# A change to a kernel

A Trainium2 kernel in Tile. Each change is traced through the code before it is run; then its result is given, and at the end why.

## The inputs

From the reference program:

~~~python
kernel_name = 'mk_seq_postln_d1_jaxref_r8_9871b7'
_drawn_inputs = setup_inputs
def setup_inputs(seed: int=0):
    np.random.seed(seed)
    _w = jnp.asarray
    def _L0_attn_setup():
        import jax, jax.numpy as jnp
        import numpy as np
        N_LAYER = 12
        N_HEAD = 16
        N_EMBD = 128
        key = jax.random.key(seed)
        k0, k1, k2 = jax.random.split(key, 3)
        B, T, C = (4, 256, N_EMBD)
        inputs_embeds = jax.random.normal(k0, (B, T, C), dtype=jnp.float32)
        Wqkv = jax.random.normal(k1, (N_LAYER, 3 * C, C), dtype=jnp.float32) * 0.0002
        bqkv = jnp.zeros((N_LAYER, 3 * C), dtype=jnp.float32)
        Wproj = jax.random.normal(k2, (N_LAYER, C, C), dtype=jnp.float32) * 0.0002
        bproj = jnp.zeros((N_LAYER, C), dtype=jnp.float32)
        return {'inputs_embeds': inputs_embeds, 'Wqkv': Wqkv, 'bqkv': bqkv, 'Wproj': Wproj, 'bproj': bproj}
    _L0_attn_in = _L0_attn_setup()
    def _L0_ffn_setup():
        import jax, jax.numpy as jnp
        import numpy as np
        DIM = 128
        HIDDEN = 384
        SCALE = 1.0 / 127.0
        def _dequant(w_int, dtype):
            return w_int.astype(dtype) * jnp.asarray(SCALE, dtype)
        key = jax.random.key(seed)
        k_x, k_g, k_u, k_d = jax.random.split(key, 4)
        x = jax.random.normal(k_x, (4, 256, DIM), dtype=jnp.float32)
        w_gate = jax.random.randint(k_g, (HIDDEN, DIM), -127, 128, dtype=jnp.int32)
        w_up = jax.random.randint(k_u, (HIDDEN, DIM), -127, 128, dtype=jnp.int32)
        w_down = jax.random.randint(k_d, (DIM, HIDDEN), -127, 128, dtype=jnp.int32)
        return {'x': x, 'w_gate': w_gate, 'w_up': w_up, 'w_down': w_down}
    _L0_ffn_in = _L0_ffn_setup()
    _d = {'L0_attn_inputs_embeds': _L0_attn_in['inputs_embeds'], 'L0_attn_Wqkv': _L0_attn_in['Wqkv'], 'L0_attn_bqkv': _L0_attn_in['bqkv'], 'L0_attn_Wproj': _L0_attn_in['Wproj'], 'L0_attn_bproj': _L0_attn_in['bproj'], 'L0_ffn_w_gate': _L0_ffn_in['w_gate'], 'L0_ffn_w_up': _L0_ffn_in['w_up'], 'L0_ffn_w_down': _L0_ffn_in['w_down']}
    _x0 = _d['L0_attn_inputs_embeds']
    _d['L0_attn_inputs_embeds'] = jax.random.normal(jax.random.fold_in(jax.random.key(seed), 1), (16, 256, 128), dtype=_x0.dtype)
    del _x0
    return _d
def setup_inputs(seed=0):
    import zlib
    import numpy as np
    out = dict(_drawn_inputs(seed))
    spreads = {'L0_attn_bqkv': (0.0, 0.8), 'L0_attn_bproj': (0.0, 0.1)}
    factors = {'L0_attn_Wqkv': 8.0, 'L0_attn_Wproj': 8.0}
    for name, (base, spread) in spreads.items():
        noise = np.random.default_rng([zlib.crc32(name.encode()), seed]).standard_normal(out[name].shape)
        drawn = base * np.exp(spread * noise) if base else spread * noise
        out[name] = jnp.asarray(drawn.astype(out[name].dtype))
    for name, factor in factors.items():
        out[name] = (out[name] * factor).astype(out[name].dtype)
    return out
~~~

## The kernel

This version passes the check below.

~~~python
import math
from contextlib import ExitStack
import concourse.bass as bass
import concourse.tile as tile
from concourse import mybir
from concourse.masks import make_identity
from concourse._compat import with_exitstack
F32 = mybir.dt.float32
F32R = mybir.dt.float32r
BF16 = mybir.dt.bfloat16
I32 = mybir.dt.int32
AF = mybir.ActivationFunctionType
ALU = mybir.AluOpType
AX = mybir.AxisListType
PSUM = bass.MemoryType.PSUM
L = 12
B = 16
T = 256
C = 128
H = 16
D = C // H
NH = 3
PB = 2
NP = B // PB
W = C + 2
QSCALE = 1.0 / 127.0
EPS = 1e-5
WSLOTS = 3
RAW = 3
NB = 2
N = PB * T
K = N // 128
WARM = 20
FOFF = -0.5
FSTEP = 0.225
LSTEP = 0.1
WLEAD = 0.6
TAILW = 0.00015
WINDOW = 30
PE, ACT, DVE, POOL, SP = "pe", "act", "dve", "pool", "sp"
AFTER = {PE: 270, ACT: 160, DVE: 200, POOL: 180, SP: 2000}
TO_PE = 300
class Val:
    def __init__(self, kind=None):
        self.kind, self.slot = kind, None
        self.writers, self.readers, self.ops, self.left = [], [], [], 0
class Op:
    def __init__(self, n, costs, emit, prio):
        self.n, self.costs, self.emit, self.prio = n, costs, emit, prio
        self.end = self.engine = None
        self.deps, self.users, self.vals = set(), [], []
class Plan:
    def __init__(self, slots):
        self.slots, self.ops = slots, []
    def op(self, costs, emit, reads=(), writes=(), prio=0.0):
        o = Op(len(self.ops), costs, emit, prio)
        for v in reads:
            o.deps.update(v.writers)
        for v in writes:
            o.deps.update(v.writers, v.readers)
            v.writers, v.readers = [o], []
        for v in reads:
            if v not in writes:
                v.readers.append(o)
        o.vals = list(dict.fromkeys([*reads, *writes]))
        for v in o.vals:
            if v.kind:
                v.left += 1
                v.ops.append(o)
        for d in o.deps:
            d.users.append(o)
        self.ops.append(o)
    def run(self):
        free = dict.fromkeys(AFTER, 0.0)
        slots = {k: [(0.0, i) for i in range(n)] for k, n in self.slots.items()}
        left = {o: len(o.deps) for o in self.ops}
        for o in reversed(self.ops):
            o.tail = min(o.costs.values()) + 300 + max((u.tail for u in o.users), default=0)
        ready = [o for o in self.ops if not left[o]]
        takes = lambda o: [v for v in o.vals if v.kind and v.slot is None]
        while ready:
            found = []
            for o in ready:
                if any(not slots[v.kind] for v in takes(o)):
                    continue
                held = max((min(slots[v.kind])[0] for v in takes(o)), default=0.0)
                best = None
                for e, c in o.costs.items():
                    t = max(free[e], held)
                    for d in o.deps:
                        wait = TO_PE if e == PE and d.engine in (ACT, DVE, POOL) else 30 if d.engine == e == PE else AFTER[d.engine]
                        t = max(t, d.end + wait)
                    if best is None or t + c < best[1]:
                        best = (t, t + c, e)
                found.append((best, o))
            assert found, "no slot is free"
            first = min(b[0] for b, _ in found)
            (_, end, e), o = min(((b, o) for b, o in found if b[0] <= first + WINDOW), key=lambda x: (x[1].prio - TAILW * x[1].tail, -x[1].tail, x[1].n))
            o.engine, o.end = e, end
            free[e] = end
            ready.remove(o)
            for v in takes(o):
                s = min(slots[v.kind])
                slots[v.kind].remove(s)
                v.slot = s[1]
            o.emit(e)
            for v in o.vals:
                if v.kind:
                    v.left -= 1
                    if not v.left:
                        slots[v.kind].append((max(x.end for x in v.ops) + 200, v.slot))
            for u in o.users:
                left[u] -= 1
                if not left[u]:
                    ready.append(u)
        assert all(o.end is not None for o in self.ops)
        self.span = max(free.values())
def mm32(n=C):
    return 4 * max(n, 96) / 2.4 + 5
def mmr(n):
    return max(107, n / 2.4 + 3)
def act(n, sbuf=False, pointers=0):
    return (94 if sbuf else 51) + 93 * pointers + n / 1.2
def dve(n, fast=False):
    return 69 + n / (1.92 if fast else 0.96)
def pool(n):
    return 147 + 2.1 * n
def flat(t):
    return t.rearrange("p a b -> p (a b)")
@with_exitstack
def linear_attention_ffn_kernel(ctx: ExitStack, tc: tile.TileContext, x, xt, wall, wq0, bias, wg, wu, wd, out):
    nc = tc.nc
    sb = ctx.enter_context(tc.tile_pool(name="sb", bufs=1))
    ps = ctx.enter_context(tc.tile_pool(name="ps", bufs=1, space=PSUM))
    new = lambda name, shape, dt=F32: sb.tile([128, *shape], dt, name=name)
    plan = Plan({"bank": 8, "raw": RAW, "weights": WSLOTS, "parts": WSLOTS})
    banks = [ps.tile([128, 512], F32, name=f"bank{i}") for i in range(8)]
    bank = lambda v: banks[v.slot]
    def copy(e, dst, src):
        if e == ACT:
            nc.scalar.copy(dst, src)
        else:
            (nc.vector if e == DVE else nc.gpsimd).tensor_copy(dst, src)
    def sub(e, dst, a, b):
        (nc.vector if e == DVE else nc.gpsimd).tensor_tensor(dst, a, b, ALU.subtract)
    def mul(e, dst, a, b):
        (nc.vector if e == DVE else nc.gpsimd).tensor_tensor(dst, a, b, ALU.mult)
    zero = new("zero", [128], BF16)
    nc.vector.memset(zero, 0.0)
    for _ in range(WARM):
        nc.tensor.matmul(banks[7][:, :128], zero, zero, start=True, stop=True)
    tst = new("tst", [B, W])
    nc.gpsimd.memset(tst[:, :, C:], 0.0)
    ident = new("ident", [128])
    make_identity(nc, ident)
    nc.vector.tensor_copy(tst[:, :, 0:C], ident.unsqueeze(1).to_broadcast([128, B, C]))
    mhalf = new("mhalf", [K])
    nc.gpsimd.memset(mhalf, -0.5)
    nc.scalar.activation(new("warm", [1]), mhalf[:, 0:1], AF.Silu)
    mask = new("mask", [128])
    nc.gpsimd.memset(mask, 1.0 / math.sqrt(D))
    m3 = mask.rearrange("p (h d) -> p h d", d=D)
    nc.gpsimd.affine_select(m3, m3, pattern=[[-D, H], [0, D]], compare_op=ALU.is_ge, fill=0.0, base=0, channel_multiplier=1)
    nc.gpsimd.affine_select(m3, m3, pattern=[[D, H], [0, D]], compare_op=ALU.is_ge, fill=0.0, base=D - 1, channel_multiplier=-1)
    center = new("center", [128])
    nc.gpsimd.tensor_scalar(center, ident, 1.0, -1.0 / C, ALU.mult, ALU.add)
    centerb = new("centerb", [128], BF16)
    nc.vector.tensor_copy(centerb, center)
    ones = sb.tile([3, C], BF16, name="ones")
    nc.gpsimd.memset(ones, 1.0)
    xts = [new(f"xt{p}", [PB * T]) for p in range(NP)]
    vx = [Val() for _ in range(NP)]
    bcol = new("bcol", [L, 4])
    wq0s = new("wq0s", [C])
    vbias, vwq0 = Val(), Val()
    def load(dst, src, vs, prio, kb=256):
        plan.op({SP: kb * 5}, lambda e: nc.sync.dma_start(dst, src), [], vs, prio)
    qgvs = [new(f"qgv{p}", [PB * W + PB * C]) for p in range(NP)]
    xtoks = [t.rearrange("p (k c) -> p k c", c=C + 1) for t in qgvs]
    vq, vgv = [Val() for _ in range(NP)], [Val() for _ in range(NP)]
    for p in range(NP):
        nc.gpsimd.memset(xtoks[p][:, :, C:], 1.0)
        load(xtoks[p][:, :, 0:C], x[p * 512 : (p + 1) * 512, :].rearrange("(k p) c -> p k c", p=128), [vq[p], vgv[p]], -9 + 0.01 * p)
        load(xts[p], xt[:, p * PB * T : (p + 1) * PB * T], [vx[p]], 2 + 0.01 * p)
    load(bcol, bias, [vbias], -8.995, 20)
    load(wq0s, wq0, [vwq0], -8.98, 60)
    wraw = [new(f"wraw{i}", [4 * C]) for i in range(RAW)]
    whl = [new(f"whl{i}", [2, 4 * C], F32R) for i in range(WSLOTS)]
    wb = [new(f"wb{i}", [3, 2 * C], BF16) for i in range(WSLOTS)]
    wres = [new(f"wres{i}", [2 * C]) for i in range(2)]
    vres = [Val(), Val()]
    wts = []
    def prep_weights(l):
        raw, hl, parts = Val("raw"), Val("weights"), Val("parts")
        wts.append((raw, hl, parts))
        prio = l - WLEAD if l else -9
        plan.op({SP: 1300}, lambda e: nc.sync.dma_start(wraw[raw.slot], wall[l]), [], [raw], prio)
        if l == 0:
            prio = 0
        a = 3 * C if l == 0 else 0
        n = 4 * C - a
        plan.op({ACT: act(n, True), DVE: dve(n, True)}, lambda e: copy(e, whl[hl.slot][:, 0, a:], wraw[raw.slot][:, a:]), [raw], [hl], prio)
        plan.op({POOL: pool(n)}, lambda e: sub(e, whl[hl.slot][:, 1, a:], wraw[raw.slot][:, a:], whl[hl.slot][:, 0, a:].bitcast(F32)), [raw], [hl], prio)
        if l == 0:
            return
        src = lambda: wraw[raw.slot][:, C : 3 * C]
        part = lambda i: wb[parts.slot][:, i]
        n, r1, r2 = 2 * C, wres[0], wres[1]
        copies, subs = {ACT: act(n, True)}, {POOL: pool(n)}
        plan.op(copies, lambda e: copy(e, part(0), src()), [raw], [parts], prio)
        plan.op(subs, lambda e: sub(e, r1, src(), part(0)), [raw, parts], [vres[0]], prio)
        plan.op(copies, lambda e: copy(e, part(1), r1), [vres[0]], [parts], prio)
        plan.op(subs, lambda e: sub(e, r2, r1, part(1)), [parts, vres[0]], [vres[1]], prio)
        plan.op(copies, lambda e: copy(e, part(2), r2), [vres[1]], [parts], prio)
    thl = [new(f"thl{p}", [2, PB, W], F32R) for p in range(NP)]
    means = new("means", [B])
    g0 = [new(f"g0_{p}", [PB, C]) for p in range(NP)]
    kvs = [new(f"kv{p}", [PB, 2, C]) for p in range(NP)]
    qss = [t[:, : PB * W].rearrange("p (a b) -> p a b", b=W) for t in qgvs]
    gvs = [t[:, PB * W :].rearrange("p (a b) -> p a b", b=C) for t in qgvs]
    yhl = [new(f"yhl{p}", [2, PB * W], F32R) for p in range(NP)]
    named = lambda: [Val() for _ in range(NP)]
    vt, vc, vhi, vlo, vm, vg0, vkv, vyh, vyl = (named() for _ in range(9))
    nmeans, tmeans = new("nmeans", [B]), new("tmeans", [B])
    def prologue(p, prio):
        bs = slice(p * PB, (p + 1) * PB)
        pg, pt = Val("bank"), Val("bank")
        N = C + 1
        def gram(e):
            for b in range(PB):
                for k in range(2):
                    xk = xtoks[p][:, 2 * b + k, :]
                    nc.tensor.matmul(bank(pg)[:, b * N : (b + 1) * N], xk[:, 0:C], xk, start=(k == 0), stop=(k == 1))
        plan.op({PE: 4 * mm32(N)}, gram, [vq[p], vgv[p]], [pg], prio)
        vn = Val()
        sums = lambda: bank(pg)[:, : PB * N].rearrange("p (b n) -> p b n", n=N)[:, :, C]
        plan.op({DVE: 75}, lambda e: nc.vector.tensor_scalar(means[:, bs], sums(), 1.0 / T, None, ALU.mult), [pg], [vm[p]], prio)
        plan.op({DVE: 75}, lambda e: nc.vector.tensor_scalar(tmeans[:, bs], sums(), -1.0, None, ALU.mult), [pg], [vn], prio)
        plan.op({DVE: 75}, lambda e: nc.vector.tensor_copy(tst[:, bs, C], means[:, bs]), [vm[p]], [vc[p]], prio)
        def rows(e):
            for b in range(PB):
                nc.tensor.transpose(bank(pt)[:, b * C : (b + 1) * C], means[:, p * PB + b : p * PB + b + 1].to_broadcast([128, 128]), ident)
        plan.op({PE: 2 * 109}, rows, [vm[p]], [pt], prio)
        mrow = kvs[p].rearrange("p a b c -> p (a b) c")
        plan.op({ACT: act(256), DVE: dve(256)}, lambda e: copy(e, flat(mrow[:, 0:PB, :]), bank(pt)[:, : PB * C]), [pt], [vkv[p]], prio)
        def less_mean(e):
            for b in range(PB):
                nc.vector.scalar_tensor_tensor(
                    g0[p][:, b, :], mrow[:, b, :], tmeans[:, p * PB + b : p * PB + b + 1], bank(pg)[:, b * N : b * N + C], ALU.mult, ALU.add)
        plan.op({DVE: 2 * (dve(C) + 61)}, less_mean, [vkv[p], vn, pg], [vg0[p]], prio)
    def center_tokens(p, prio):
        bs = slice(p * PB, (p + 1) * PB)
        x3 = xts[p].rearrange("p (b t) -> p b t", t=T)
        vn = Val()
        plan.op({POOL: 150}, lambda e: nc.gpsimd.tensor_scalar(nmeans[:, bs], means[:, bs], -1.0, 0.0, ALU.mult, ALU.add), [vm[p]], [vn], prio)
        for b in range(PB):
            plan.op({ACT: act(T, True, 1)}, lambda e, b=b: nc.scalar.activation(
                x3[:, b, :], x3[:, b, :], AF.Identity, bias=nmeans[:, p * PB + b : p * PB + b + 1]), [vn], [vx[p]], prio)
    kb, vb, vbb, qc = new("kb", [B]), new("vb", [B]), new("vbb", [B, 32]), new("qc", [B])
    vkb, vvb, vvc, vqc = (Val() for _ in range(4))
    cs, cr, csum = new("cs", [3, B], BF16), [new(f"cr{i}", [B]) for i in range(2)], new("csum", [2, B])
    vcs, vcr = Val(), Val()
    def offsets(l, prio):
        raw, _, parts = wts[l]
        pc = Val("bank")
        c = tst[:, :, C]
        step = lambda cost, f, reads, writes: plan.op({DVE: cost}, f, reads, writes, prio)
        if l == 0:
            def mm(e):
                for s in range(3):
                    nc.tensor.matmul(bank(pc)[:, s * B : (s + 1) * B], wraw[raw.slot][:, s * C : (s + 1) * C], c, start=True, stop=True)
            plan.op({PE: 3 * 214}, mm, [raw, *vc], [pc], prio)
            src = lambda s: bank(pc)[:, s * B : (s + 1) * B]
            step(133, lambda e: nc.vector.tensor_scalar(qc, src(0), bcol[:, 0, 0:1], None, ALU.add), [pc, vbias], [vqc])
            k, v, sums = (lambda: src(1)), (lambda: src(2)), pc
        else:
            step(75, lambda e: nc.vector.tensor_copy(cs[:, 2], c), vc, [vcs])
            step(75, lambda e: nc.vector.tensor_tensor(cr[0], c, cs[:, 2], ALU.subtract), [*vc, vcs], [vcr])
            step(75, lambda e: nc.vector.tensor_copy(cs[:, 1], cr[0]), [vcr], [vcs])
            step(75, lambda e: nc.vector.tensor_tensor(cr[1], cr[0], cs[:, 1], ALU.subtract), [vcs], [vcr])
            step(75, lambda e: nc.vector.tensor_copy(cs[:, 0], cr[1]), [vcr], [vcs])
            def mm(e):
                for s in range(2):
                    for i in range(3):
                        nc.tensor.matmul(bank(pc)[:, s * 3 * B : (s * 3 + 3 - i) * B], wb[parts.slot][:, i, s * C : (s + 1) * C], flat(cs[:, i:, :]), start=(i == 0), stop=(i == 2))
            plan.op({PE: 6 * 27}, mm, [parts, vcs], [pc], prio)
            sums = Val()
            step(dve(6 * B), lambda e: nc.vector.tensor_reduce(
                csum, bank(pc)[:, : 6 * B].rearrange("p (s i b) -> p s b i", i=3, b=B), AX.X, ALU.add), [pc], [sums])
            k, v = (lambda: csum[:, 0]), (lambda: csum[:, 1])
        step(133, lambda e: nc.vector.tensor_scalar(vb, v(), bcol[:, l, 2:3], None, ALU.add), [sums, vbias], [vvc])
        step(133, lambda e: nc.vector.tensor_scalar(kb, k(), bcol[:, l, 1:2], float(T), ALU.add, ALU.mult), [sums, vbias], [vkb])
        step(dve(32 * B), lambda e: nc.vector.transpose(flat(vbb), vb.unsqueeze(2).to_broadcast([128, B, 32])), [vvc], [vvb])
        step(133, lambda e: nc.vector.tensor_scalar(c, c, bcol[:, l, 3:4], None, ALU.add), [vbias, *vhi], vc)
    def layer(l, p, prio):
        raw, whv, _ = wts[l]
        bs = slice(p * PB, (p + 1) * PB)
        hl = lambda i, s, n=1: whl[whv.slot][:, i, s * C : (s + n) * C]
        hi, lo, ts = thl[p][:, 0], thl[p][:, 1], flat(tst[:, bs, :])
        kv, qs, gv, yh, yl = kvs[p], qss[p], gvs[p], yhl[p][:, 0], yhl[p][:, 1]
        if l == 0:
            def fill(e):
                nc.gpsimd.memset(qs[:, :, C:], 0.0)
                nc.gpsimd.tensor_copy(qs[:, :, C], qc[:, bs])
            plan.op({POOL: 300}, fill, [vqc], [vq[p]], prio)
            plan.op({ACT: act(256, True), DVE: dve(256, True)}, lambda e: copy(e, qs[:, :, 0:C], wq0s.unsqueeze(1).to_broadcast([128, PB, C])), [vwq0], [vq[p]], prio)
            tk = lambda b: wraw[raw.slot][:, C : 2 * C]
            tv = lambda b: wraw[raw.slot][:, 2 * C : 3 * C]
            src = [raw]
        else:
            pkv, pq = Val("bank"), Val("bank")
            def mm_kv(e):
                for b in range(PB):
                    o = bank(pkv)[:, b * 2 * C : (b + 1) * 2 * C]
                    nc.tensor.matmul(o, hi[:, b, 0:C], hl(0, 1, 2), start=True, stop=False)
                    nc.tensor.matmul(o, hi[:, b, 0:C], hl(1, 1, 2), start=False, stop=False)
                    nc.tensor.matmul(o, lo[:, b, 0:C], hl(0, 1, 2), start=False, stop=True)
            plan.op({PE: 6 * mmr(256)}, mm_kv, [vhi[p], vlo[p], whv], [pkv], prio)
            plan.op({ACT: act(512), DVE: dve(512)}, lambda e: copy(e, kv.rearrange("p a b c -> p (a b c)"), bank(pkv)), [pkv], [vkv[p]], prio)
            def mm_q(e):
                o = bank(pq)[:, : PB * W]
                nc.tensor.matmul(o, hl(0, 0), flat(hi), start=True, stop=False)
                nc.tensor.matmul(o, hl(0, 0), flat(lo), start=False, stop=False)
                nc.tensor.matmul(o, hl(1, 0), flat(hi), start=False, stop=True)
            plan.op({PE: 3 * mmr(PB * W)}, mm_q, [vhi[p], vlo[p], whv], [pq], prio + 0.3)
            plan.op({ACT: act(PB * W), DVE: dve(PB * W)}, lambda e: copy(e, flat(qs), bank(pq)[:, : PB * W]), [pq], [vq[p]], prio + 0.3)
            plan.op({DVE: 130}, lambda e: nc.vector.tensor_scalar(qs[:, :, C], qs[:, :, C], bcol[:, l, 0:1], None, ALU.add), [vbias], [vq[p]], prio + 0.3)
            tk = lambda b: kv[:, b, 0, :]
            tv = lambda b: kv[:, b, 1, :]
            src = [vkv[p]]
        if l == L - 1:
            plan.op({POOL: pool(PB * C)}, lambda e: nc.gpsimd.tensor_tensor(
                tst[:, bs, 0:C], tst[:, bs, 0:C], ident.unsqueeze(1).to_broadcast([128, PB, C]), ALU.add), [vhi[p], vlo[p]], [vt[p]], prio)
        pgv, pm, py, pw = (Val("bank") for _ in range(4))
        def mm_gv(e):
            for b in range(PB):
                nc.tensor.matmul(bank(pgv)[:, b * C : (b + 1) * C], g0[p][:, b, :], tv(b), start=True, stop=True)
        plan.op({PE: 2 * mm32()}, mm_gv, [vg0[p], *src], [pgv], prio)
        plan.op({ACT: act(256), DVE: dve(256)}, lambda e: copy(e, flat(gv), bank(pgv)[:, : PB * C]), [pgv], [vgv[p]], prio)
        def mm_m(e):
            if l == 0:
                nc.tensor.matmul(bank(pm)[:, : PB * C], tk(0), flat(gv), start=True, stop=True)
            else:
                for b in range(PB):
                    nc.tensor.matmul(bank(pm)[:, b * C : (b + 1) * C], tk(b), gv[:, b, :], start=True, stop=True)
        plan.op({PE: 2 * mm32()}, mm_m, [vgv[p], vvb, vkb, *src], [pm], prio)
        def outer(e):
            for b in range(PB):
                gb = p * PB + b
                nc.vector.scalar_tensor_tensor(
                    gv[:, b, :].rearrange("p (a b) -> p a b", b=32),
                    vbb[:, gb, :].unsqueeze(1).to_broadcast([128, 4, 32]),
                    kb[:, gb : gb + 1],
                    bank(pm)[:, b * C : (b + 1) * C].rearrange("p (a b) -> p a b", b=32),
                    ALU.mult, ALU.add,
                )
        plan.op({DVE: 2 * (dve(C) + 61)}, outer, [pm, vvb, vkb], [vgv[p]], prio)
        plan.op({POOL: pool(PB * C)}, lambda e: mul(e, gv, gv, mask.unsqueeze(1).to_broadcast([128, PB, C])), [], [vgv[p]], prio)
        def mm_y(e):
            for b in range(PB):
                nc.tensor.matmul(bank(py)[:, b * W : (b + 1) * W], gv[:, b, :], qs[:, b, :], start=True, stop=True)
        plan.op({PE: 2 * mm32(W)}, mm_y, [vgv[p], vq[p]], [py], prio)
        plan.op({ACT: act(PB * W), DVE: dve(PB * W)}, lambda e: copy(e, yh, bank(py)[:, : PB * W]), [py], [vyh[p]], prio)
        plan.op({DVE: dve(PB * W)}, lambda e: nc.vector.tensor_tensor(yl, bank(py)[:, : PB * W], yh.bitcast(F32), ALU.subtract), [py, vyh[p]], [vyl[p]], prio)
        def mm_w(e):
            o = bank(pw)[:, : PB * W]
            nc.tensor.matmul(o, hl(1, 3), yh, start=True, stop=False)
            nc.tensor.matmul(o, hl(0, 3), yh, start=False, stop=False)
            nc.tensor.matmul(o, hl(0, 3), yl, start=False, stop=True)
        plan.op({PE: 3 * mmr(PB * W)}, mm_w, [vyh[p], vyl[p], whv], [pw], prio)
        plan.op({DVE: dve(PB * W)}, lambda e: nc.vector.tensor_tensor(ts, bank(pw)[:, : PB * W], ts, ALU.add), [pw], [vt[p], vc[p]], prio)
        if l < L - 1:
            plan.op({ACT: act(PB * W, True)}, lambda e: copy(e, flat(hi), ts), [vt[p], vc[p]], [vhi[p]], prio)
            plan.op({POOL: pool(PB * W)}, lambda e: sub(e, flat(lo), ts, flat(hi).bitcast(F32)), [vt[p], vc[p], vhi[p]], [vlo[p]], prio)
    fw = {n: new(f"wf{n}", [NH * C], F32R) for n in "gud"}
    fi = new("wint", [NH * C], I32)
    vfi, vfw = Val(), {n: Val() for n in "gud"}
    ctxs = []
    for p in range(NP):
        t = {f"{n}{j}": new(f"{n}{j}_{p}", [512], F32R) for n in ("hh", "hl") for j in range(NB)}
        t.update({
            "tt": qgvs[p][:, PB * W : PB * W + 2 * C], "x1": kvs[p].rearrange("p a b c -> p (a b c)"), "sg0": xts[p], "sg1": qgvs[p][:, :512],
            "xh": flat(yhl[p])[:, :512], "xl": thl[p].rearrange("p a b c -> p (a b c)")[:, :512],
            "mv": new(f"mv{p}", [4, 2]), "ve": new(f"ve{p}", [4]), "rs": new(f"rs{p}", [4]), "nb": new(f"nb{p}", [4]), "st": new(f"st{p}", [4, 6]),
            "cr": new(f"crow{p}", [PB]), "cp": new(f"cp{p}", [PB, 3], BF16), "cq": sb.tile([3, PB * C], BF16, name=f"cq{p}"),
        })
        ctxs.append(t)
    def prep_ffn(prio):
        for n, src in (("g", wg), ("u", wu), ("d", wd)):
            load(fi, src, [vfi], prio, 192)
            plan.op({ACT: act(384, True), DVE: dve(384, True)}, lambda e, n=n: copy(e, fw[n], fi), [vfi], [vfw[n]], prio)
    def ffn(p, prio):
        x = xts[p]
        t = lambda n: ctxs[p][n]
        bs = slice(p * PB, (p + 1) * PB)
        chunks = lambda a: a.rearrange("p (k c) -> p k c", c=C)
        v = {n: Val() for n in ("cr", "cp", "cq", "tt", "st", "rs", "nb", "x1", "xh", "xl", "sg0", "sg1", "hh0", "hh1", "hl0", "hl1")}
        def op(costs, emit, reads, writes):
            plan.op(costs, emit, reads, writes, prio)
        def norm(src, centred):
            xs, rows = t("x1"), lambda: bank(src)
            cut = lambda a, k: a[:, k * C : (k + 1) * C]
            def stats(e):
                if e == ACT:
                    for k in range(K):
                        nc.scalar.activation(cut(xs, k), cut(rows(), k), AF.Square, scale=1 / math.sqrt(C), accum_out=t("mv")[:, k, 1:2])
                else:
                    for k in range(K):
                        nc.vector.bn_stats(t("st")[:, k, :], cut(rows(), k))
                    for k in range(K):
                        nc.vector.bn_aggr(t("mv")[:, k, :], t("st")[:, k, :])
            costs = {DVE: K * (dve(C) + 70)}
            if centred:
                costs[ACT] = K * (act(C) + 93)
            op(costs, stats, [src], [v["st"], v["x1"]])
            def rstd(e):
                nc.gpsimd.tensor_scalar(t("ve"), t("mv")[:, :, 1], 1.0, EPS, ALU.mult, ALU.add)
                nc.gpsimd.tensor_tensor(t("rs"), t("ve"), mhalf, ALU.pow)
            op({POOL: 1220}, rstd, [v["st"]], [v["rs"]])
            def scale(e):
                if centred and e == DVE:
                    nc.vector.tensor_tensor(chunks(xs), chunks(rows()), t("rs").unsqueeze(2).to_broadcast([128, K, C]), ALU.mult)
                    return
                for k in range(K):
                    d, r, rs = cut(xs, k), cut(rows(), k), t("rs")[:, k : k + 1]
                    if centred:
                        nc.scalar.activation(d, r, AF.Copy, scale=rs)
                    elif e == DVE:
                        nc.vector.tensor_scalar(d, r, t("mv")[:, k, 0:1], rs, ALU.subtract, ALU.mult)
                    else:
                        nc.scalar.activation(d, r, AF.Identity, bias=t("nb")[:, k : k + 1], scale=rs)
            if centred:
                costs = {DVE: dve(N), ACT: K * act(C, False, 1)}
            else:
                op({DVE: 75}, lambda e: nc.vector.scalar_tensor_tensor(t("nb"), t("mv")[:, :, 0], -1.0, t("rs"), ALU.mult, ALU.mult), [v["rs"], v["st"]], [v["nb"]])
                costs = {DVE: K * 319, ACT: K * act(C, False, 2)}
            op(costs, scale, [src, v["rs"], v["st"], v["nb"]], [v["x1"]])
        ptt, pc, pr, px, pd, po = (Val("bank") for _ in range(6))
        def tr_t(e):
            for b in range(PB):
                nc.tensor.matmul(bank(ptt)[:, b * C : (b + 1) * C], tst[:, p * PB + b, 0:C], center, start=True, stop=True)
        op({PE: PB * mm32()}, tr_t, [vt[p]], [ptt])
        op({ACT: act(PB * C), DVE: dve(PB * C)}, lambda e: copy(e, t("tt"), bank(ptt)[:, : PB * C]), [ptt], [v["tt"]])
        small = {DVE: 72, POOL: 150}
        eng = lambda e: nc.vector if e == DVE else nc.gpsimd
        op(small, lambda e: eng(e).tensor_tensor(t("cr"), tst[:, bs, C], means[:, bs], ALU.add), [vc[p], vm[p]], [v["cr"]])
        for i in range(3):
            op(small, lambda e, i=i: eng(e).tensor_copy(t("cp")[:, :, i], t("cr")), [v["cr"]], [v["cp"]])
            if i < 2:
                op(small, lambda e, i=i: eng(e).tensor_tensor(t("cr"), t("cr"), t("cp")[:, :, i], ALU.subtract), [v["cp"]], [v["cr"]])
        def tr_c(e):
            for b in range(PB):
                nc.tensor.matmul(bank(pc)[:3, b * C : (b + 1) * C], t("cp")[:, b, :], centerb, start=True, stop=True)
        op({PE: PB * 56}, tr_c, [v["cp"]], [pc])
        op({ACT: act(PB * C), DVE: dve(PB * C)}, lambda e: copy(e, t("cq"), bank(pc)[:3, : PB * C]), [pc], [v["cq"]])
        def mm_r(e):
            rows = chunks(t("cq")).unsqueeze(2).to_broadcast([3, PB, 2, C])
            nc.tensor.matmul(bank(pr), ones, rows, start=True, stop=False)
            for k in range(K):
                nc.tensor.matmul(bank(pr)[:, k * C : (k + 1) * C], x[:, k * 128 : (k + 1) * 128], t("tt")[:, (k // 2) * C : (k // 2 + 1) * C], start=False, stop=(k == K - 1))
        op({PE: K * mm32() + mmr(N)}, mm_r, [vx[p], v["tt"], v["cq"]], [pr])
        norm(pr, True)
        def tr_x(e):
            for k in range(K):
                nc.tensor.transpose(bank(px)[:, k * 128 : (k + 1) * 128], t("x1")[:, k * C : (k + 1) * C], ident)
        op({PE: K * 109}, tr_x, [v["x1"]], [px])
        op({DVE: dve(N)}, lambda e: copy(e, t("x1"), bank(px)), [px], [v["x1"]])
        op({ACT: act(N, True), DVE: dve(N, True)}, lambda e: copy(e, t("xh"), t("x1")), [v["x1"]], [v["xh"]])
        op({DVE: dve(N), POOL: pool(N)}, lambda e: sub(e, t("xl"), t("x1"), t("xh").bitcast(F32)), [v["x1"], v["xh"]], [v["xl"]])
        for n in range(NH):
            sg, hh, hlo = f"sg{n % 2}", f"hh{n % NB}", f"hl{n % NB}"
            pgate, pup = Val("bank"), Val("bank")
            for key, o in (("g", pgate), ("u", pup)):
                def mm_x(e, key=key, o=o, n=n):
                    ws = fw[key][:, n * C : (n + 1) * C]
                    nc.tensor.matmul(bank(o), ws, t("xh"), start=True, stop=False)
                    nc.tensor.matmul(bank(o), ws, t("xl"), start=False, stop=True)
                op({PE: 2 * mmr(N)}, mm_x, [v["xh"], v["xl"], vfw[key]], [o])
            op({ACT: act(N)}, lambda e, sg=sg, o=pgate: nc.scalar.activation(t(sg), bank(o), AF.Silu, scale=QSCALE), [pgate], [v[sg]])
            op({DVE: dve(N)}, lambda e, sg=sg, o=pup: nc.vector.tensor_tensor(t(sg), bank(o), t(sg), ALU.mult), [pup], [v[sg]])
            op({ACT: act(N, True), DVE: dve(N, True)}, lambda e, sg=sg, hh=hh: copy(e, t(hh), t(sg)), [v[sg]], [v[hh]])
            op({POOL: pool(N), DVE: dve(N)}, lambda e, sg=sg, hh=hh, hlo=hlo: sub(e, t(hlo), t(sg), t(hh).bitcast(F32)), [v[sg], v[hh]], [v[hlo]])
            def mm_d(e, n=n, hh=hh, hlo=hlo):
                ws = fw["d"][:, n * C : (n + 1) * C]
                nc.tensor.matmul(bank(pd), ws, t(hh), start=(n == 0), stop=False)
                nc.tensor.matmul(bank(pd), ws, t(hlo), start=False, stop=(n == NH - 1))
            op({PE: 2 * mmr(N)}, mm_d, [v[hh], v[hlo], vfw["d"]], [pd])
        op({DVE: dve(N)}, lambda e: nc.vector.scalar_tensor_tensor(t("sg0"), bank(pd), QSCALE * QSCALE, t("x1"), ALU.mult, ALU.add), [pd, v["x1"]], [v["sg0"]])
        def tr_o(e):
            for k in range(K):
                nc.tensor.transpose(bank(po)[:, k * C : (k + 1) * C], t("sg0")[:, k * 128 : (k + 1) * 128], ident)
        op({PE: K * 109}, tr_o, [v["sg0"]], [po])
        norm(po, False)
        r0 = p * N
        op({SP: 2.6 * N}, lambda e: nc.sync.dma_start(out[r0 : r0 + N, :].rearrange("(k p) c -> p k c", p=128), chunks(t("x1"))), [v["x1"]], [])
    prep_weights(0)
    for p in range(NP):
        prologue(p, -1)
    for l in range(L):
        if l + 1 < L:
            prep_weights(l + 1)
        offsets(l, l - 0.1)
        for p in range(NP):
            layer(l, p, l + (LSTEP * p if l == L - 1 else 0))
        if l < NP:
            center_tokens(l, l + 2)
    prep_ffn(L - 2)
    for p in range(NP):
        ffn(p, L + FOFF + FSTEP * p)
    with tc.manual_schedule():
        plan.run()
def kernel(**inputs):
    import numpy as np
    import concourse.bacc as bacc
    from concourse.bass_utils import run_bass_kernel_spmd
    a = {k: np.asarray(v) for k, v in inputs.items()}
    x = a["L0_attn_inputs_embeds"]
    wqkv, wproj = a["L0_attn_Wqkv"], a["L0_attn_Wproj"]
    wall = np.concatenate([wqkv.transpose(0, 2, 1), wproj.transpose(0, 2, 1)], axis=2)
    bias = np.concatenate([a["L0_attn_bqkv"].reshape(L, 3, C), a["L0_attn_bproj"].reshape(L, 1, C)], axis=1)
    arrays = {
        "x": x.reshape(B * T, C),
        "xt": x.transpose(2, 0, 1).reshape(C, B * T),
        "wall": wall,
        "wq0": wqkv[0, :C],
        "bias": bias.transpose(2, 0, 1),
        "wg": a["L0_ffn_w_gate"].T,
        "wu": a["L0_ffn_w_up"].T,
        "wd": a["L0_ffn_w_down"].T.reshape(NH, C, C).transpose(1, 0, 2).reshape(C, NH * C),
    }
    arrays = {k: np.ascontiguousarray(v) for k, v in arrays.items()}
    nc = bacc.Bacc("TRN2", target_bir_lowering=False, num_devices=1)
    args = [nc.dram_tensor(k, v.shape, mybir.dt.from_np(v.dtype), kind="ExternalInput").ap() for k, v in arrays.items()]
    args.append(nc.dram_tensor("out", (B * T, C), F32, kind="ExternalOutput").ap())
    with tile.TileContext(nc) as tc:
        linear_attention_ffn_kernel(tc, *args)
    r = run_bass_kernel_spmd(nc, [arrays], core_ids=[0])
    return r.results[0]["out"].reshape(B, T, C)
~~~

## The check

Each version is built for the chip and then run in the instruction-level simulator with its race detector on. The run must end, and the outputs must be finite and agree with the reference within bounds. A version can fail by a data race, a semaphore race, a deadlock, NaN or inf, wrong values, a read of memory that it has not written, or a refusal by the build. The simulator fills memory that was never written with NaN and refuses most reads of bytes that still belong to an earlier tile. Tile gives a tile its slot at its first write; tiles of one tag take their slots in the order in which the code first writes them, while other ready work may be reordered; a deadlock over slots is found when the kernel is built. The race detector takes semaphore waits and drains, with what follows from them, as order. Queue order serves between TensorE's matmuls and transposes, except in the row-tile case below; on another engine it does not order a compute instruction's write after an earlier compute instruction's read, whatever the distance. It also counts as data races, when nothing orders them, two engines on one PSUM bank and 32-partition quadrant, reads included; two matmuls from different row tiles of one tiling mode into one bank and quadrant; and two Pool instructions in which different Q7 cores both read or both write the same 16 partitions, the cores being counted from each operand's start partition. A wait on an engine's compute instruction covers its earlier compute instructions. Most reads of SBUF or PSUM bytes last written under another tensor's name are refused, padding included.

## Change 1, to the kernel above

~~~diff
--- before.py
+++ after.py
@@ -162,10 +162,11 @@
     m3 = mask.rearrange("p (h d) -> p h d", d=D)
     nc.gpsimd.affine_select(m3, m3, pattern=[[-D, H], [0, D]], compare_op=ALU.is_ge, fill=0.0, base=0, channel_multiplier=1)
     nc.gpsimd.affine_select(m3, m3, pattern=[[D, H], [0, D]], compare_op=ALU.is_ge, fill=0.0, base=D - 1, channel_multiplier=-1)
-    center = new("center", [128])
+    identb = new("identb", [128], BF16)
+    nc.vector.tensor_copy(identb, ident)
+    center, centerr = new("center", [128]), new("centerr", [128], F32R)
     nc.gpsimd.tensor_scalar(center, ident, 1.0, -1.0 / C, ALU.mult, ALU.add)
-    centerb = new("centerb", [128], BF16)
-    nc.vector.tensor_copy(centerb, center)
+    nc.vector.tensor_copy(centerr, center)
     ones = sb.tile([3, C], BF16, name="ones")
     nc.gpsimd.memset(ones, 1.0)
     xts = [new(f"xt{p}", [PB * T]) for p in range(NP)]
@@ -189,6 +190,7 @@
     wb = [new(f"wb{i}", [3, 2 * C], BF16) for i in range(WSLOTS)]
     wres = [new(f"wres{i}", [2 * C]) for i in range(2)]
     vres = [Val(), Val()]
+    wmean = new("wmean", [1])
     wts = []
     def prep_weights(l):
         raw, hl, parts = Val("raw"), Val("weights"), Val("parts")
@@ -197,6 +199,13 @@
         plan.op({SP: 1300}, lambda e: nc.sync.dma_start(wraw[raw.slot], wall[l]), [], [raw], prio)
         if l == 0:
             prio = 0
+        if l == L - 1:
+            def less_mean(e):
+                wp = wraw[raw.slot][:, 3 * C :]
+                nc.vector.tensor_reduce(wmean, wp, AX.X, ALU.add)
+                nc.vector.tensor_scalar(wmean, wmean, -1.0 / C, None, ALU.mult)
+                nc.vector.tensor_scalar(wp, wp, wmean, None, ALU.add)
+            plan.op({DVE: 500}, less_mean, [], [raw], prio)
         a = 3 * C if l == 0 else 0
         n = 4 * C - a
         plan.op({ACT: act(n, True), DVE: dve(n, True)}, lambda e: copy(e, whl[hl.slot][:, 0, a:], wraw[raw.slot][:, a:]), [raw], [hl], prio)
@@ -291,7 +300,14 @@
         step(133, lambda e: nc.vector.tensor_scalar(vb, v(), bcol[:, l, 2:3], None, ALU.add), [sums, vbias], [vvc])
         step(133, lambda e: nc.vector.tensor_scalar(kb, k(), bcol[:, l, 1:2], float(T), ALU.add, ALU.mult), [sums, vbias], [vkb])
         step(dve(32 * B), lambda e: nc.vector.transpose(flat(vbb), vb.unsqueeze(2).to_broadcast([128, B, 32])), [vvc], [vvb])
-        step(133, lambda e: nc.vector.tensor_scalar(c, c, bcol[:, l, 3:4], None, ALU.add), [vbias, *vhi], vc)
+        if l < L - 1:
+            step(133, lambda e: nc.vector.tensor_scalar(c, c, bcol[:, l, 3:4], None, ALU.add), [vbias, *vhi], vc)
+    mb, vmb = new("mb", [B]), Val()
+    def shares(prio):
+        pc = Val("bank")
+        plan.op({DVE: 133}, lambda e: nc.vector.tensor_scalar(mb, means, bcol[:, L - 1, 3:4], None, ALU.add), [vbias, *vm], [vmb], prio)
+        plan.op({PE: 214}, lambda e: nc.tensor.matmul(bank(pc)[:, :B], center, mb, start=True, stop=True), [vmb], [pc], prio)
+        plan.op({DVE: 133}, lambda e: nc.vector.tensor_copy(mb, bank(pc)[:, :B]), [pc], [vmb], prio)
     def layer(l, p, prio):
         raw, whv, _ = wts[l]
         bs = slice(p * PB, (p + 1) * PB)
@@ -329,8 +345,10 @@
             tv = lambda b: kv[:, b, 1, :]
             src = [vkv[p]]
         if l == L - 1:
-            plan.op({POOL: pool(PB * C)}, lambda e: nc.gpsimd.tensor_tensor(
-                tst[:, bs, 0:C], tst[:, bs, 0:C], ident.unsqueeze(1).to_broadcast([128, PB, C]), ALU.add), [vhi[p], vlo[p]], [vt[p]], prio)
+            def rest(e):
+                nc.gpsimd.tensor_copy(tst[:, bs, 0:C], center.unsqueeze(1).to_broadcast([128, PB, C]))
+                nc.gpsimd.tensor_copy(tst[:, bs, C], mb[:, bs])
+            plan.op({POOL: pool(PB * C)}, rest, [vhi[p], vlo[p], vmb], [vt[p], vc[p]], prio)
         pgv, pm, py, pw = (Val("bank") for _ in range(4))
         def mm_gv(e):
             for b in range(PB):
@@ -366,8 +384,11 @@
             o = bank(pw)[:, : PB * W]
             nc.tensor.matmul(o, hl(1, 3), yh, start=True, stop=False)
             nc.tensor.matmul(o, hl(0, 3), yh, start=False, stop=False)
-            nc.tensor.matmul(o, hl(0, 3), yl, start=False, stop=True)
-        plan.op({PE: 3 * mmr(PB * W)}, mm_w, [vyh[p], vyl[p], whv], [pw], prio)
+            nc.tensor.matmul(o, hl(0, 3), yl, start=False, stop=(l < L - 1))
+            if l == L - 1:
+                nc.tensor.matmul(o, centerr, flat(hi), start=False, stop=False)
+                nc.tensor.matmul(o, centerr, flat(lo), start=False, stop=True)
+        plan.op({PE: (3 if l < L - 1 else 5) * mmr(PB * W)}, mm_w, [vyh[p], vyl[p], vhi[p], vlo[p], whv], [pw], prio)
         plan.op({DVE: dve(PB * W)}, lambda e: nc.vector.tensor_tensor(ts, bank(pw)[:, : PB * W], ts, ALU.add), [pw], [vt[p], vc[p]], prio)
         if l < L - 1:
             plan.op({ACT: act(PB * W, True)}, lambda e: copy(e, flat(hi), ts), [vt[p], vc[p]], [vhi[p]], prio)
@@ -438,19 +459,19 @@
         ptt, pc, pr, px, pd, po = (Val("bank") for _ in range(6))
         def tr_t(e):
             for b in range(PB):
-                nc.tensor.matmul(bank(ptt)[:, b * C : (b + 1) * C], tst[:, p * PB + b, 0:C], center, start=True, stop=True)
-        op({PE: PB * mm32()}, tr_t, [vt[p]], [ptt])
+                nc.tensor.transpose(bank(ptt)[:, b * C : (b + 1) * C], tst[:, p * PB + b, 0:C], ident)
+        op({PE: 2 * 109}, tr_t, [vt[p]], [ptt])
         op({ACT: act(PB * C), DVE: dve(PB * C)}, lambda e: copy(e, t("tt"), bank(ptt)[:, : PB * C]), [ptt], [v["tt"]])
         small = {DVE: 72, POOL: 150}
-        eng = lambda e: nc.vector if e == DVE else nc.gpsimd
-        op(small, lambda e: eng(e).tensor_tensor(t("cr"), tst[:, bs, C], means[:, bs], ALU.add), [vc[p], vm[p]], [v["cr"]])
+        c, vr = tst[:, bs, C], vc[p]
         for i in range(3):
-            op(small, lambda e, i=i: eng(e).tensor_copy(t("cp")[:, :, i], t("cr")), [v["cr"]], [v["cp"]])
+            op(small, lambda e, i=i, c=c: copy(e, t("cp")[:, :, i], c), [vr], [v["cp"]])
             if i < 2:
-                op(small, lambda e, i=i: eng(e).tensor_tensor(t("cr"), t("cr"), t("cp")[:, :, i], ALU.subtract), [v["cp"]], [v["cr"]])
+                op(small, lambda e, i=i, c=c: sub(e, t("cr"), c, t("cp")[:, :, i]), [vr, v["cp"]], [v["cr"]])
+            c, vr = t("cr"), v["cr"]
         def tr_c(e):
             for b in range(PB):
-                nc.tensor.matmul(bank(pc)[:3, b * C : (b + 1) * C], t("cp")[:, b, :], centerb, start=True, stop=True)
+                nc.tensor.matmul(bank(pc)[:3, b * C : (b + 1) * C], t("cp")[:, b, :], identb, start=True, stop=True)
         op({PE: PB * 56}, tr_c, [v["cp"]], [pc])
         op({ACT: act(PB * C), DVE: dve(PB * C)}, lambda e: copy(e, t("cq"), bank(pc)[:3, : PB * C]), [pc], [v["cq"]])
         def mm_r(e):
@@ -496,6 +517,7 @@
     prep_weights(0)
     for p in range(NP):
         prologue(p, -1)
+    shares(L - 4)
     for l in range(L):
         if l + 1 < L:
             prep_weights(l + 1)
~~~

### Trace

1. Hunks in order.
 - Setup: `identb` (BF16, 256 B) replaces `centerb`; `centerr` (F32R, 512 B) is new.
 - `wmean` (4 B). For l = 11, a new DVE op `less_mean` rewrites `wraw[raw.slot][:, 384:512]`.
 - `offsets`: the update of `c` is skipped at l = 11. New `mb` ([128,16]) and `shares`, which uses one bank.
 - `layer` at l = 11: `rest` on Pool overwrites `tst[:, bs, 0:C]` and column C.
 - `mm_w`: `stop` moves; two more F32R matmuls at l = 11; its reads gain `vhi[p]`, `vlo[p]`.
 - `ffn`: `tr_t` becomes a transpose; the `cr`/`cp` chain starts from `tst[:, bs, C]`; `tr_c` uses `identb`.
 - `shares(L - 4)` is called after the prologues.

2. Space, since the total is close. Large tiles in bytes per partition: tst 8320, xts 16384, qgv 8 × 2080 padded = 16640, wraw 6144, whl 12288, wb 4608, wres 2048, thl 16640, g0 8192, kvs 16384, yhl 16640, fw 4608, wint 1536, hh/hl 65536, cq 4096. These sum to 200064. The small tiles of the old version come to about 5850 and the per-pair ones to 8 × 288 = 2304, so about 208220. The change adds 256 + 512 + 32 + 64 − 256 = 608, giving about 208830. The Trainium skill's SBUF page puts the usable size at about 208 KiB, 212992 bytes. It fits with about 4 KiB left. PSUM still has the same eight bank tiles.

3. New constants: who writes them first? `make_identity(nc, ident)` precedes `tensor_copy(identb, ident)`. `center` is written by Pool before `tensor_copy(centerr, center)`. All precede `plan.run()`, and Tile tracks the cross-engine dependency. `centerr` is rounded to F32R by a DVE copy, as the other F32R operands are. Its values 127/128 and −1/128 need few mantissa bits, so rounding loses nothing.

4. `less_mean`, l = 11. `plan.op({DVE: 500}, less_mean, [], [raw], prio)` makes it follow the DMA into `raw`; the later copies list `[raw]` in reads and depend on it. Is the mean along the right axis? `wall[l]` columns 384:512 hold `wproj.transpose(0, 2, 1)`, so partition = input and free = output. Centering the output means subtracting each row's free-axis mean: reduce over X, times −1/128, added back as a [128,1] scalar. Correct. Three dependent DVE instructions sit in a row; the Trainium skill's VectorE page warns that a pointer scalar can be read stale with no semaphore. Outside `tile_critical`, Tile emits the semaphores from its access history, and `rstd` on Pool chains dependent instructions in one op too. `wmean` is one tile under its own name, so no slot conflict arises. Columns 128:384, which feed `wb`, are unchanged.

5. `shares`. The first op reads `bcol` and all eight `vm`, and writes `mb`. The matmul multiplies `center` (symmetric, F32) by `mb`, [128,128] by [128,16], into bank columns 0:16. The copy writes `mb` again with `pc` as its read; `vmb.readers` holds the matmul, so the write waits for it. `rest` lists `vmb` and sees the last copy. The value is center·(means + bproj of layer 11). The bank is taken at the matmul and freed by a copy that takes no slot, so `no slot is free` cannot start here.

6. `rest` overwrites column C. Who still needs the old `c`? `offsets(11)` reads it in `cs[:, 2]` and `cr[0]`, both listing `*vc`; layer 10's hi and lo copies list `vc[p]`. `rest` writes `[vt[p], vc[p]]`, so it depends on all these readers, and `offsets(11)` is planned before `layer(11, p)`. Column 129 stays zero from the memset and is not touched. Both Pool copies start at partition 0 and write disjoint columns. This closes as ordered.

7. Does the algebra hold at l = 11? Previously tst = M + I + Wy, with c = c10 + bproj + Wy_c, then plus means, then centred. Now tst starts as center, and column C as center·(means + bproj). `mm_w` adds center·(hi + lo), which is center·M in columns 0:128 and center·c10 in column 128, and the centred Wproj times y. Does hi hold c10 without bproj? Layer 10 writes hi from `ts` before `offsets(11)`, and `offsets(11)` no longer adds it. So bproj of layer 11 enters once, through `mb`. The sums agree.

8. `mm_w` flags, bank `pw`, 260 columns (1040 bytes, one bank): for l < 11, start / middle / stop as before. At l = 11: start=True, three False, stop on the fifth. Only the first clears bits. Operands are F32R throughout, `flat(hi)` being [128,260].

9. Aliases. hi and lo are now read later, and ffn's `xl` is a view of `thl[p]` under a fresh Val. Could `xl` be written before `mm_w` at l = 11 has been emitted? `xl` follows x1, `pr`, `tt`, `ptt`, `vt[p]`, whose last writer is the add after `mm_w`. Emission order is therefore right and Tile sees the same tile for its semaphore. For l < 11 the extra readers of `vhi` precede the next hi copy through `pw` and `ts`.

10. ffn chain, three trips. i=0: cp[:,:,0] = c, cr = c − cp0, reads `vc[p]`. Then c becomes `t("cr")`, vr becomes `v["cr"]`. i=1: cp1 from cr, cr updated in place. i=2: cp2. Lambdas bind `c=c`, and the Vals are taken at call time. `sub` and `copy` on DVE or Pool touch SBUF only. `tr_c` with `identb` moves each bf16 part exactly; the ones matmul sums the three rows.

11. `tr_t`: a transpose gives tst as [in, out], the layout that tst.T·center had; F32 into F32 PSUM, like `tr_x`. `norm(pr, True)` may use Square without a mean; step 7's result is centred to rounding, so that holds. Could the shifted schedule run out of banks? `pd` is the long-held bank in ffn; eight would have to be open at once, against priorities staggered by 0.225. Prologue priorities are unchanged.

12. Weighing: no certain fault found. The riskiest new access is the `rest` overwrite of column C, closed by writes `[vt[p], vc[p]]` after the `*vc` readers; next is the late hi/lo read under the `xl` alias, closed by the path through `vt[p]`. Residual risk lies in builder acceptance of small operands and in the altered schedule. The forecast is that it passes.

Verdict before the run: it passes the check (chance of passing: 90 in 100).

### Result

The version passed the check.

## Why change 1 passed

A near version read memory that it had not written, or went out of bounds:

~~~text
RuntimeError: Attempt to read data for sbuf tensor mb_196 (id: 89) accessed memory that's uninitialized
~~~

From that version to this one:

~~~diff
--- before.py
+++ after.py
@@ -518,4 +518,5 @@
     for p in range(NP):
         prologue(p, -1)
+    shares(L - 4)
     for l in range(L):
         if l + 1 < L:
@@ -526,5 +527,4 @@
         if l < NP:
             center_tokens(l, l + 2)
-    shares(L - 4)
     prep_ffn(L - 2)
     for p in range(NP):
~~~

The easiest place to break was the new read of `mb`: at the last layer `rest` runs `nc.gpsimd.tensor_copy(tst[:, bs, C], mb[:, bs])`. It lists `vmb`, but the code's rule in `Plan.op` is that a read depends on `v.writers` as they stand when the op is planned. Priority cannot add a missing dependency.

Here `shares(L - 4)` stands after the prologues, so `*vm` already has its writers. It also stands before the layer loop, so `vmb.writers` holds the final copy of `bank(pc)` into `mb` when `layer(11, p)` plans `rest`. All eight pairs wait for it.

The near version called `shares(L - 4)` after the loop. `vmb` then had no writer when `rest` was planned. Worse, `o.deps.update(v.writers, v.readers)` made the first write of `mb` wait for all eight `rest` ops, so the early read was certain on every schedule. The message names tensor `mb_196` as uninitialized but not the instruction. Every other read of `mb` follows its first write, so `rest` is the reader that the code leaves.

On a chip. No chip run of this version is shown, and a pass in the simulator leaves that open.

The trace in hindsight. The forecast was right. Step 5 decided it: "`rest` lists `vmb` and sees the last copy" is true, but it does not say that this hangs on `shares` being planned before `layer(11, p)`. Step 1 only notes the call's place. No step that the verdict rests on is false; only the aside in step 3 is too wide, since the other F32R operands are not all made by a DVE copy: `hi` is copied on ACT and `lo` is subtracted on Pool. The recount of step 2 gives 208,832 bytes against about 208 KiB. Step 12 ranks the overwrite of column C first, while the near run shows that the read of `mb` beside it was the more fragile access. In step 11 the doubt about banks was closed by a guess from the stagger of 0.225, without a count of open banks. The pass settles that doubt for this schedule, and also builder acceptance and the residual schedule risk of step 12.

To carry over. When a change adds a producer to a planner that builds dependencies from the writers known so far, check that the producer is planned after its inputs' writers and before every consumer. A listed read or a lower priority number does not replace that order.
